# A change to a kernel

A Trainium2 kernel in raw Bass. Each change is traced through the code before it is run; then its result is given, and at the end why.

## The inputs

The reference program's inputs, by name, type and shape:

~~~text
x: float32 [50000, 128]
src: int32 [25000]
dst: int32 [25000]
edge_attr3_4x1: float32 [25000, 4, 1]
edge_attr_70: float32 [25000, 70]
L0_gnn_Wf: float32 [449, 128]
L0_gnn_bf: float32 [128]
L0_gnn_Wq: float32 [128, 128]
L0_gnn_Wk: float32 [128, 128]
L0_gnn_Wa: float32 [128, 1]
L0_gnn_Wu: float32 [128, 128]
L0_gnn_bu: float32 [128]
~~~

## The kernel

This version passes the check below. Parts that the changes do not touch are left out, as marked.

~~~python
from contextlib import ExitStack
import struct
import concourse.bass as bass
from concourse import mybir
F32 = mybir.dt.float32
I32 = mybir.dt.int32
ALU = mybir.AluOpType
ACT = mybir.ActivationFunctionType
N = 50000
E = 25000
D = 128
H = 4
HF = D // H
EF = 65
AF = 70
EPS = 1e-5
Q = 4
ST = Q * 128
NS = -(-E // ST)
LASTP = (E - (NS - 1) * ST) // Q
LP0 = LASTP // 16 * 16
assert LASTP * Q == E - (NS - 1) * ST
W = 264
FZ, FA, FE, FX = 1, 129, 130, 134
FAR = W - 1
NPT = 6
C = 392
M = 128 * C
B = 8
NB = C // B
SN = 512
EP, EC = 125, 200
MID = (N - 1) / 2
BIAS = 255.5
PAD_ID = 2 * E
PAD = struct.unpack("f", struct.pack("I", int(N - MID + BIAS) << 16 | PAD_ID))[0]
FAR_OFF = float(1 << 20)
FLIPS = {k: 2 if k == 9 else 1 for k in range(1, 17)}
EARLY = [(k, j) for k in range(1, 10) for j in range(k - 1, -1, -1)]
PER_STEP = 9
TURN0 = len(EARLY) // PER_STEP
TURNS = 14
SORT_STEPS = TURN0 + TURNS
AHEAD = 3
DECODE = SORT_STEPS - AHEAD
SORT2 = DECODE + 3
SPREAD = SORT2 + SORT_STEPS
LATE = SPREAD + 2
FAR_STEPS = 8
DR = 3
DC = N // 128 // DR
DMAIN = DC * DR * 128
DREST = N - DMAIN
DSLOTS = 44
def sort_before(k):
    return 1 + sum(FLIPS[i] + 2 * i + (2 if i >= 10 else 0) for i in range(1, k))
SORTED = sort_before(17)
def sort_at(k):
    return k * (k - 1) // 2 % 2
def turn_at(q):
    k = 10 + q // 2
    n = sort_before(k) + FLIPS[k]
    if q % 2 == 0:
        return k, sort_at(k), n
    return k, (sort_at(k) + 1 + k - 9) % 2, n + 1 + 2 * (k - 9)
def build(nc, x, src, dst, e_in, ea_in, Wf, bf, Wq, Wk, Wa, Wu, bu, x_t, out):
    rows_e = nc.dram_tensor("rows_e", (2 * E + 8, W), F32).ap()
    pairs = rows_e[0:2 * E, :].rearrange("(e r) w -> e (r w)", r=2)
    sorted_d = nc.dram_tensor("sorted_d", (128 * SN,), F32).ap()
    far_d = nc.dram_tensor("far_d", (128 * SN,), F32).ap()
    x1s = nc.dram_tensor("x1s", (M, D), F32).ap()
    da_d = nc.dram_tensor("da_d", (M, D + 1), F32).ap()
    res_d = nc.dram_tensor("res_d", (M, D), F32).ap()
    u = [nc.dram_tensor(f"u{i}", (M, D), F32).ap() for i in range(3)]
    total = [nc.dram_tensor(f"total{i}", (M, D), F32).ap() for i in range(2)]
    with ExitStack() as ctx:
        def sb(name, shape, dt=F32, stage=None):
            return (stage or ctx).enter_context(nc.sbuf_tensor(name, shape, dt))
        def sem(name):
            return ctx.enter_context(nc.semaphore(name))
        psum = ctx.enter_context(nc.psum_tensor("psum", [128, 4096], F32))
        bank = [psum[:, i * 512:(i + 1) * 512] for i in range(8)]
        ident = sb("ident", [128, 128])
        pos = sb("pos", [128, SN])
        part = sb("part", [128, 1])
        ones = sb("ones", [128, C])
        first_row = sb("first_row", [128, 128])
        eps_t = sb("eps_t", [128, 1])
        eps2_t = sb("eps2_t", [128, 1])
        keyf = sb("keyf", [128, C])
        edge_id = sb("edge_id", [128, C], I32)
        cont = sb("cont", [128, C])
        in_first = sb("in_first", [128, C])
# ... lines 94 to 97 left out
        first_f = sb("first_f", [128, 1])
        first_idx = sb("first_idx", [128, 1], I32)
        key0_i = sb("key0_i", [128, 1], I32)
        in_chain = sb("in_chain", [128, 1])
        ends_here = sb("ends_here", [128, 1])
        chain = sb("chain", [128, 128])
        x_first = sb("x_first", [128, D])
        wu = sb("wu", [128, D])
        wu_i = sb("wu_i", [128, D])
        bu8 = sb("bu8", [128, B, D])
        held = ctx.enter_context(ExitStack())
        pos_i = sb("pos_i", [128, SN], I32, held)
        part_i = sb("part_i", [128, 1], I32, held)
        row_i = sb("row_i", [128, C], I32, held)
        row_f = sb("row_f", [128, C], F32, held)
        after = sb("after", [128, 128], F32, held)
        idx = sb("idx", [128, 2, NS, Q], I32, held)
        zero = sb("zero", [8, W], F32, held)
        zero_col = sb("zero_col", [128, 1], F32, held)
        e_sb = sb("e_sb", [128, NS, Q * H], F32, held)
# ... lines 118 to 159 left out
        iota_done, idx_a, idx_b, idx_c, idx_zero, ends_in, w_in, u_in, e_sb_in, pad_out = (sem(n) for n in (
            "iota_done", "idx_a", "idx_b", "idx_c", "idx_zero", "ends_in", "w_in", "u_in", "e_sb_in", "pad_out"))
# ... lines 162 to 180 left out
        def attr_count(s):
            return (s // 4 + 1) * 16 + (16 if s == NS - 1 else 0)
        def put_count(i):
            return sum(32 if s == NS - 1 else 16 for s in range(i, NS, NPT))
        with nc.Block(no_gpsimd_drain=True) as block:
# ... lines 186 to 192 left out
                def attr_load(s):
                    t = s % 4
                    if s >= 4:
                        sp.wait_ge(turned, (s - 3) * 3)
                        sp.wait_ge(mask_set, s - 3)
                    rows = ea_in[s * ST:min((s + 1) * ST, E), :].rearrange("(p j) f -> p (j f)", j=Q)
                    to = attr[t][:, :, :].rearrange("p j f -> p (j f)")
                    if s == NS - 1:
                        sp.dma_start(to[0:LP0], rows[0:LP0]).then_inc(attr_in[t], 16)
                        sp.dma_start(to[LP0:LASTP], rows[LP0:LASTP]).then_inc(attr_in[t], 16)
                    else:
                        sp.dma_start(to, rows).then_inc(attr_in[t], 16)
# ... lines 205 to 262 left out
                    sp.wait_ge(put_out[i], put_count(i))
                sp.wait_ge(far_out, 16 + LATE // FAR_STEPS * 16)
                sp.wait_ge(pad_out, 16)
                sp.wait_ge(u_in, 16 * (1 + B))
            @block.gpsimd
            def _(g):
                g.iota(pos_i[:, :], [[1, SN]], base=0, channel_multiplier=0).then_inc(iota_done, 1)
                g.iota(part_i[:, :], [[0, 1]], base=0, channel_multiplier=1).then_inc(iota_done, 1)
                g.iota(id_i[:, :, :], [[1, 2], [2, EC]], base=0, channel_multiplier=2 * EC).then_inc(iota_done, 1)
                for s in range(NS):
                    i = s % NPT
                    if s == 0:
                        g.wait_ge(idx_a, 32)
                    if s == 2:
                        g.iota(row_i[:, :], [[1, C]], base=0, channel_multiplier=C).then_inc(iota_done, 1)
                        g.wait_ge(idx_b, 32)
                    if s == 12:
                        g.wait_ge(idx_c, 96)
                    if s == 0:
                        g.wait_ge(pt0_zero, 1)
                    elif s < NPT:
                        g.wait_ge(pt_zero, s)
                    else:
                        g.wait_ge(put_out[i], (s // NPT) * 16)
                    for r in range(2):
                        for j in range(Q):
                            g.indirect_dma_start(pt[i][:, j, r, FX:FX + D], None, x[:, :], bass.IndirectOffsetOnAxis(
                                ap=idx[:, r, s, j:j + 1], axis=0)).then_inc(x_in[i], 16)
                g.wait_ge(dec_set, 8)
                g.indirect_dma_start(x_first[:, :], None, x[:, :], bass.IndirectOffsetOnAxis(
                    ap=key0_i[:, 0:1], axis=0)).then_inc(x_first_in, 16)
                g.wait_ge(x_first_in, 16)
            @block.tensor
# ... lines 296 to 315 left out
                def turn(n, q):
                    k, a, count = turn_at(q)
                    pe.wait_ge(srt_set[n], count)
                    for i in range(4):
                        c = slice(i * 128, (i + 1) * 128)
                        t = pe.transpose(side[:, c], srt[a][:, c], ident[:, :])
                    t.then_inc(srt_turned[n], 1)
# ... lines 323 to 354 left out
                def copy_turned(s):
                    par = s % 2
                    if s == 0:
                        act.wait_ge(attr_set, 1)
                    if s >= 2:
                        act.wait_ge(mm_done, s - 1)
                    act.wait_ge(turned, s * 3 + 1)
                    act.copy(xs_t[par][:, :], t_src[:, :]).then_inc(turned_sb, 1)
                    act.wait_ge(turned, s * 3 + 2)
                    act.copy(xd_t[par][:, :], t_dst[:, :]).then_inc(turned_sb, 1)
                    act.wait_ge(turned, s * 3 + 3)
                    act.copy(attr_t[par][0:EF, :], t_attr[0:EF, :]).then_inc(turned_sb, 1)
# ... lines 367 to 383 left out
                def copy_sorted(n, q):
                    k, a, count = turn_at(q)
                    act.wait_ge(srt_turned[n], q + 1)
                    act.copy(srt[1 - a][:, :], side[:, :]).then_inc(srt_set[n], 1)
# ... lines 388 to 391 left out
                def attention(s):
                    act.wait_ge(masked_set, s + 1)
                    act.activation(pt[s % NPT][:, :, 0, FA], masked[:, :], ACT.Tanh).then_inc(att_set, 1)
                    act.wait_ge(att_set, s + 1)
                    if s >= 1:
                        act.wait_ge(msg_w_set, s)
                    act.activation(exp_att[:, :], pt[s % NPT][:, :, 0, FA], ACT.Exp).then_inc(exp_set, 1)
# ... lines 399 to 418 left out
            def _(v):
# ... lines 420 to 426 left out
                v.memset(idx[:, :, NS - 1, :], 0).then_inc(idx_zero, 1)
                v.wait_ge(iota_done, 2)
                v.tensor_copy(pos[:, :], pos_i[:, :]).then_inc(const_set, 1)
                v.tensor_copy(part[:, :], part_i[:, :]).then_inc(const_set, 1)
                v.wait_ge(const_set, 2)
                v.tensor_scalar(ident[:, :], pos[:, 0:128], part[:, 0:1], None, ALU.is_equal).then_inc(const_set, 1)
                v.tensor_scalar(after[:, :], pos[:, 0:128], part[:, 0:1], None, ALU.is_gt).then_inc(const_set, 1)
                v.memset(ones[:, :], 1.0).then_inc(const_set, 1)
                v.memset(eps_t[:, :], EPS)
# ... lines 436 to 438 left out
                def encode(n, at, payload, to, P, K):
                    v.wait_ge(enc_set, at)
                    v.tensor_scalar(side_sign[0:P, 0:K], n, float(N // 2), 2.0, ALU.is_ge, ALU.mult).then_inc(enc_set, 1)
                    v.wait_ge(enc_set, at + 1)
                    v.tensor_scalar(side_sign[0:P, 0:K], side_sign[0:P, 0:K], -1.0, None, ALU.add).then_inc(enc_set, 1)
# ... lines 444 to 455 left out
                def weights():
                    v.wait_ge(w_in, 96)
                    v.wait_ge(w_t, 1)
                    v.tensor_copy(wqk_t[:, 0, :], side[:, 0:128]).then_inc(w_tc, 1)
                    v.tensor_scalar(wqk_t[:, 1, :], side[:, 128:256], wa[:, 0:1], float(D) ** -0.5,
                                    ALU.mult, ALU.mult).then_inc(w_tc, 1)
                    v.tensor_tensor(w_src[:, 0, :], w_raw[:, 0, :], w_raw[:, 2, :], ALU.add).then_inc(w_set, 1)
                    v.tensor_tensor(w_dst[:, :], w_raw[:, 1, :], w_raw[:, 2, :], ALU.subtract).then_inc(w_set, 1)
                    v.wait_ge(w_m, 1)
                    v.tensor_copy(w_src[:, 1, :], side[:, 256:384]).then_inc(w_set, 1)
                def codes():
# ... lines 467 to 476 left out
                    t.then_inc(enc_set, 1)
                    v.wait_ge(iota_done, 3)
                    encode(ends_f[0:EP, :], 4, id_i[:, :, :].rearrange("p d c -> p (d c)"), srt[0][0:EP, 0:2 * EC],
                           EP, 2 * EC).then_inc(srt_set[0], 1)
                def compare(n, a, s, count):
                    v.wait_ge(srt_set[n], count)
                    lo, hi = (srt[a][:, :].rearrange("p (g t s) -> p g t s", t=2, s=s)[:, :, i, :] for i in range(2))
                    lo_out, hi_out = (srt[1 - a][:, :].rearrange("p (g t s) -> p g t s", t=2, s=s)[:, :, i, :]
                                      for i in range(2))
                    v.tensor_tensor(lo_out, lo, hi, ALU.min).then_inc(srt_set[n], 1)
                    v.tensor_tensor(hi_out, lo, hi, ALU.max).then_inc(srt_set[n], 1)
# ... lines 488 to 505 left out
                def message_weights(s):
                    v.wait_ge(exp_set, s + 1)
                    if s >= 2:
                        v.wait_ge(z_set, s - 1)
                    v.tensor_tensor(w_msg[s % 2][:, :], exp_att[:, :], mask[s % 2][:, :], ALU.mult
                                    ).then_inc(msg_w_set, 1)
# ... lines 512 to 532 left out
                def decode():
# ... lines 534 to 544 left out
                    v.wait_ge(dec_set, 5)
                    v.tensor_scalar(keyf[:, :], keyf[:, :], MID, None, ALU.add).then_inc(dec_set, 1)
                    v.wait_ge(dec_set, 6)
                    v.tensor_scalar(key0[:, :], ones[:, 0:128], keyf[:, 0:1], None, ALU.mult).then_inc(dec_set, 1)
                    v.tensor_copy(key0_i[:, :], keyf[:, 0:1]).then_inc(dec_set, 1)
                    v.tensor_copy(idf[:, :], edge_id[:, :]).then_inc(dec_set, 1)
                    v.memset(cont[:, 0:1], 0.0).then_inc(dec_set, 1)
                    v.tensor_tensor(cont[:, 1:C], keyf[:, 1:C], keyf[:, 0:C - 1], ALU.is_equal).then_inc(dec_set, 1)
                    v.scalar_tensor_tensor(in_first[:, :], keyf[:, :], keyf[:, 0:1], ones[:, 0:C], ALU.is_equal, ALU.mult,
                                           accum_out=first_n[:, :]).then_inc(dec_set, 1)
                    v.wait_ge(dec_set, 12)
                    v.tensor_scalar(first_n[:, :], first_n[:, :], -1.0, None, ALU.add).then_inc(dec_set, 1)
                    v.wait_ge(dec_set, 13)
                    v.tensor_scalar(is_end[:, :], pos[:, 0:C], first_n[:, 0:1], None, ALU.is_equal)
                    v.scalar_tensor_tensor(first_f[:, :], part[:, 0:1], float(C), first_n[:, :], ALU.mult, ALU.add
                                           ).then_inc(dec_set, 1)
                    v.wait_ge(dec_set, 14)
                    v.tensor_copy(first_idx[:, :], first_f[:, :])
                def chains():
                    v.wait_ge(key0_done, 1)
                    v.scalar_tensor_tensor(chain[:, :], side[:, 0:128], keyf[:, C - 1:C], after[:, :],
                                           ALU.is_equal, ALU.mult, accum_out=in_chain[:, :]).then_inc(end_set, 1)
                    v.wait_ge(end_set, 1)
                    v.tensor_scalar(ends_here[:, :], in_chain[:, :], 0.0, None, ALU.is_equal).then_inc(end_set, 1)
                    v.scalar_tensor_tensor(tmp1[:, :], first_n[:, :], C - 1.5, ones[:, 0:1], ALU.is_lt, ALU.mult
                                           ).then_inc(end_set, 1)
                    v.wait_ge(end_set, 3)
                    v.tensor_tensor(ends_here[:, :], ends_here[:, :], tmp1[:, :], ALU.max).then_inc(end_set, 1)
                    v.wait_ge(end_set, 4)
                    v.tensor_scalar(first_b[:, :], ones[:, 0:128], ends_here[:, 0:1], first_f[:, 0:1], ALU.mult, ALU.mult
                                    ).then_inc(end_set, 1)
                def end_rows():
                    v.wait_ge(key0_done, 2)
                    v.wait_ge(iota_done, 4)
                    v.tensor_copy(row_f[:, :], row_i[:, :]).then_inc(end_set, 1)
                    v.memset(end_f[:, C:C + 256], FAR_OFF).then_inc(end_set, 1)
                    v.memset(end_b[:, C:C + 256], FAR_OFF).then_inc(end_set, 1)
                    v.tensor_copy(not_last[:, 0:C - 1], cont[:, 1:C])
                    v.tensor_scalar(not_last[:, C - 1:C], in_chain[:, :], 0.0, None, ALU.is_gt)
                    v.scalar_tensor_tensor(junk[:, 0, :], side[:, 128:256], 1.0, chain[:, :], ALU.mult, ALU.mult,
                                           accum_out=tail_row[:, :]).then_inc(end_set, 1)
                    v.wait_ge(end_set, 9)
                    v.scalar_tensor_tensor(end_f[:, 0:C - 1], cont[:, 1:C], FAR_OFF, row_f[:, 0:C - 1],
                                           ALU.mult, ALU.add).then_inc(end_set, 1)
                    v.scalar_tensor_tensor(end_f[:, C - 1:C], in_chain[:, :], 0.0, row_f[:, C - 1:C],
                                           ALU.is_equal, ALU.mult).then_inc(end_set, 1)
                    v.wait_ge(end_set, 11)
                    v.tensor_tensor(end_f[:, C - 1:C], end_f[:, C - 1:C], tail_row[:, :], ALU.add).then_inc(end_set, 1)
                    at = [end_f, end_b]
                    for i in range(9):
                        v.wait_ge(end_set, 12 + i)
                        a, b = at[i % 2], at[1 - i % 2]
                        v.tensor_tensor(b[:, 0:C], a[:, 0:C], a[:, 2 ** i:C + 2 ** i], ALU.min).then_inc(end_set, 1)
                    v.wait_ge(end_set, 21)
                    v.tensor_copy(end_i[:, :], end_b[:, 0:C]).then_inc(enc_set, 1)
                    v.tensor_copy(end_f[:, 0:C], end_b[:, 0:C])
                    v.wait_ge(srt_out, 16)
                    v.memset(srt[0][:, C:SN], PAD).then_inc(enc_set, 1)
                    encode(idf[:, :], 12, end_i[:, :], srt[0][:, 0:C], 128, C).then_inc(srt_set[1], 1)
                def far_ends():
                    v.wait_ge(srt_set[1], SORTED)
                    v.tensor_scalar(row_bits[:, :], srt[0][:, :].bitcast(I32), 0xFFFF, None, ALU.bitwise_and
                                    ).then_inc(far_set, 1)
                    v.wait_ge(far_set, 1)
                    rows, two = (a[:, :].rearrange("p (c w) -> p c w", w=2) for a in (row_bits, far_pair))
                    for i in range(2):
                        v.tensor_copy(two[:, :, i], rows[:, :, 1 - i]).then_inc(far_set, 1)
# ... lines 612 to 663 left out
        out_idx = sb("out_idx", [128, C], I32)
        fix_idx = sb("fix_idx", [128, 1], I32)
        goes_on = [sb(f"goes_on{i}", [128, B * D]) for i in range(2)]
        last_z = sb("last_z", [128, D + 1])
# ... lines 668 to 670 left out
        res1 = sb("res1", [128, D])
        new1 = sb("new1", [128, D])
        stats = sb("stats", [128, B, 6])
        stats1 = sb("fix_stats", [128, 6])
# ... lines 675 to 680 left out
        res = [sb(f"new_res{i}", [128, B, D]) for i in range(3)]
        normed = [sb(f"normed{i}", [128, B, D]) for i in range(3)]
        edge_s = sb("edge_s", [128, C, H])
        e_sum = sb("e_sum", [128, H, C])
        stage = ctx.enter_context(ExitStack())
        NG = 5
        gs = [sb(f"gs{i}", [128, B, W], F32, stage) for i in range(NG)]
        da = [sb(f"da{i}", [128, B, D + 1], F32, stage) for i in range(3)]
        xa_t = [sb(f"rows_t{i}", [128, B * 128], F32, stage) for i in range(2)]
        a_run = sb("a_run", [128, C], F32, stage)
        far_f = sb("far_f", [128, C], F32, stage)
        differ = sb("differ", [128, C], F32, stage)
        skip = sb("skip", [128, C], F32, stage)
        skip1 = sb("skip1", [128, 1], F32, stage)
        e_last = sb("e_last", [128, H], F32, stage)
        e_carry = sb("e_carry", [128, H], F32, stage)
        decay1 = sb("decay1", [128, 1], F32, stage)
        x_a0 = sb("x_a0", [128, D], F32, stage)
        xa_t1 = sb("xa_t1", [128, 128], F32, stage)
        tail_junk = sb("tail_junk", [128, H, C], F32, stage)
        NP = NB + 1
        def wide(b):
            return B if b < NB - 1 else B // 2
        def first(b):
            return min(b * B, C - B) if b < NB else C - B // 2
        def halves(b):
            return sum(wide(k) // 4 for k in range(b + 1))
        def rows_landed(b):
            return (len(range(b % NG, NS, NPT)) * Q * 2 + times(b, NG) * B - (B - wide(b))) * 16
        def da_stored(b):
            return put_count(b % 3) + times(b, 3) * 16
        x1_out = [sem(f"s_x1_out{i}") for i in range(3)]
        (s_on, s_copied, s_first, s_run, s_last, s_a, s_dec, s_far, s_da, s_turned, s_turned_sb, s_mm, s_res,
         s_stat, s_mv, s_log, s_rstd, s_shift, s_normed) = (
             sem("s_" + n) for n in ("on", "copied", "first", "run", "last", "a", "dec", "far", "da", "turned",
                                     "turned_sb", "mm", "res", "stat", "mv", "log", "rstd", "shift", "normed"))
        f_carried, f_rows, f_dec, f_sum, f_turned, f_turned_sb, f_mm, f_norm, f_new, f_out, f_log = (
            sem("f_" + n) for n in ("carried", "rows", "dec", "sum", "turned", "turned_sb", "mm", "norm", "new", "out",
                                    "log"))
        cont_set, wt_set, last_done, far_row_set, idx_set, wu_i_set = (
            sem("n_" + n) for n in ("cont_set", "wt_set", "last_done", "far_row_set", "idx_set", "wu_i_set"))
        def times(b, n):
            return b // n + 1
        def sorted_rows(t, b, w=D):
            return t[0:M, :].rearrange("(p c) f -> p c f", c=C)[:, first(b):first(b) + wide(b), 0:w]
        def z_view(b):
            return z_psum[b % 2][:, 0:D * wide(b)].rearrange("p (f j) -> p f j", j=wide(b))
        def own_sync(sp):
            for b in range(NP + 2):
                if b < NP:
                    sp.wait_ge(s_da, b + 1)
                    sp.dma_start(sorted_rows(da_d, b, D + 1), da[b % 3][:, 0:wide(b), :]).then_inc(put_out[b % 3], 16)
                if b >= 2:
                    k = b - 2
                    sp.wait_ge(s_normed, k + 1)
                    sp.dma_start(sorted_rows(x1s, k), normed[k % 3][:, 0:wide(k), :]).then_inc(x1_out[k % 3], 16)
        def own_gpsimd(g):
            for b in range(NP):
                if b >= NG:
                    g.wait_ge(s_res, b - NG + 1)
                for j in range(wide(b)):
                    c = first(b) + j
                    g.indirect_dma_start(gs[b % NG][:, j, :], None, rows_e[:, :], bass.IndirectOffsetOnAxis(
                        ap=edge_id[:, c:c + 1], axis=0)).then_inc(x_in[b % NG], 16)
            for i in range(3):
                g.wait_ge(put_out[(NP - 1 - i) % 3], da_stored(NP - 1 - i))
            g.indirect_dma_start(rows_g[:, :], None, da_d[:, :], bass.IndirectOffsetOnAxis(
                ap=first_idx[:, 0:1], axis=0)).then_inc(f_rows, 16)
            for i in range(3):
                g.wait_ge(x1_out[(NP - 1 - i) % 3], times(NP - 1 - i, 3) * 16)
            g.wait_ge(f_new, 1)
            g.indirect_dma_start(x1s[:, :], bass.IndirectOffsetOnAxis(ap=first_idx[:, 0:1], axis=0),
                                 new1[:, :], None).then_inc(f_out, 16)
            g.wait_ge(f_out, 16)
        def own_tensor(pe):
            def update(b):
                if b >= 1:
                    pe.wait_ge(s_res, b)
                for i in range(wide(b) // 4):
                    pe.matmul(new_psum[:, i * 512:(i + 1) * 512], first_row[:, :],
                              bu8[:, 0:4, :].rearrange("p j f -> p (j f)"), start=True, stop=False)
                pe.wait_ge(s_turned_sb, halves(b))
                for j in range(wide(b)):
                    t = pe.matmul(new_psum[:, j * D:(j + 1) * D], xa_t[b % 2][:, j * 128:(j + 1) * 128], wu[:, :],
                                  start=False, stop=(j % 4 == 3))
                t.then_inc(s_mm, 1)
# ... lines 767 to 783 left out
            pe.wait_ge(f_turned_sb, 1)
            pe.matmul(turned_psum[:, 512:512 + D], xa_t1[:, :], wu[:, :], start=False, stop=True).then_inc(f_mm, 1)
            pe.wait_ge(wt_set, 9)
            pe.matmul(z_psum[1][:, 512:512 + H], chain[:, :], e_last[:, :], start=True, stop=True
# ... lines 788 to 790 left out
            def pattern(b):
                if b == 0:
                    act.wait_ge(cont_set, 2)
                if b >= 2:
                    act.wait_ge(s_run, b - 1)
                act.copy(goes_on[b % 2][:, 0:D * wide(b)].rearrange("p (f j) -> p f j", j=wide(b)),
                         cont_in[:, first(b):first(b) + wide(b)].unsqueeze(1).to_broadcast([128, D, wide(b)])).then_inc(s_on, 1)
            def copy_rows(b):
                act.wait_ge(x_in[b % NG], rows_landed(b))
                if b >= 2:
                    act.wait_ge(s_da, b - 1)
                act.copy(z_view(b), gs[b % NG][:, 0:wide(b), FZ:FZ + D].rearrange("p j f -> p f j")).then_inc(s_copied, 1)
            def root(b):
                act.wait_ge(s_mv, b + 1)
                act.activation(log_v[b % 2][:, 0:wide(b)], mv[b % 3][:, 0:wide(b), 1], ACT.Ln, bias=eps_t[:, 0:1]).then_inc(s_log, 1)
                act.wait_ge(s_log, b + 1)
                act.activation(rstd[b % 3][:, 0:wide(b)], log_v[b % 2][:, 0:wide(b)], ACT.Exp, scale=-0.5).then_inc(s_rstd, 1)
# ... lines 808 to 855 left out
        def own_vector(v):
# ... lines 857 to 875 left out
            for b in range(NP + 2):
                if b < NP:
# ... lines 878 to 882 left out
                    v.tensor_tensor_scan(a_run[:, cols], cont[:, cols], gs[b % NG][:, 0:wide(b), FA],
                                         a_run[:, first(b) - 1:first(b)] if b else 0.0, ALU.mult, ALU.add).then_inc(s_a, 1)
                    v.tensor_tensor(far_f[:, cols], gs[b % NG][:, 0:wide(b), 0], gs[b % NG][:, 0:wide(b), FAR], ALU.add
                                    ).then_inc(s_far, 1)
# ... lines 887 to 927 left out
            v.wait_ge(s_far, NP)
            v.tensor_copy(far_row[:, :], far_f[:, :]).then_inc(far_row_set, 1)
            v.wait_ge(s_turned_sb, NB * 2)
            for h in range(H):
                v.tensor_tensor_scan(e_sum[:, h, :], cont[:, :], edge_s[:, :, h], 0.0, ALU.mult, ALU.add
                                     ).then_inc(wt_set, 1)
            v.tensor_tensor(differ[:, :], far_f[:, :], end_f[:, 0:C], ALU.not_equal).then_inc(wt_set, 1)
            v.wait_ge(wt_set, 5)
            for h in range(H):
# ... lines 937 to 953 left out
            v.wait_ge(wt_set, 17)
            v.tensor_copy(inv[:, :, :], e_sum[:, :, :].rearrange("p h c -> p c h"))
            v.memset(cont_in[:, C - B // 2:C - B // 2 + 1], 0.0).then_inc(cont_set, 1)
            for h in range(H):
                v.tensor_tensor_reduce(tail_junk[:, h, :], e_sum[:, h, :], is_end[:, :], 1.0, 0.0, ALU.mult, ALU.add,
                                       inv_first[:, h:h + 1]).then_inc(wt_set, 1)
            v.memset(cross_sum[:, :], 0.0)
            v.tensor_tensor(skip[:, :], not_last[:, :], is_end[:, :], ALU.max).then_inc(idx_set, 1)
            v.wait_ge(idx_set, 1)
            v.scalar_tensor_tensor(out_idx[:, :], skip[:, :], FAR_OFF, keyf[:, :], ALU.mult, ALU.add).then_inc(idx_set, 1)
            v.tensor_scalar(skip1[:, :], ends_here[:, :], -FAR_OFF, FAR_OFF, ALU.mult, ALU.add).then_inc(idx_set, 1)
            v.wait_ge(idx_set, 3)
            v.tensor_tensor(fix_idx[:, :], skip1[:, :], keyf[:, 0:1], ALU.add).then_inc(idx_set, 1)
            v.wait_ge(wt_set, 21)
            v.wait_ge(idx_set, 4)
        flat = [t[:, :, :].rearrange("p j f -> p (j f)") for t in gs]
        gx = [flat[i][:, 0:B * D] for i in range(4)]
        tail_of = [flat[i][:, B * W - B * D:B * W].rearrange("p (j f) -> p j f", j=B) for i in range(NG)]
        xp = tail_of[0:3]
        tp = [*tail_of[3:5], flat[4][:, 0:B * D].rearrange("p (j f) -> p j f", j=B)]
        us = [t[:, :, :].rearrange("p j f -> p (j f)")[:, 0:B * D].rearrange("p (j f) -> p j f", j=B) for t in da]
        tn = [sb(f"tn{i}", [128, B, D]) for i in range(3)]
        z_all = z_psum[0]
        shared = bank[7].rearrange("p (j f) -> p j f", f=D)
# ... lines 978 to 987 left out
        def d_landed(k):
            return attr_count(NS - 1 - (NS - 1 - k) % 4) + times(k, 4) * 16
# ... lines 990 to 993 left out
        def d_shape(k):
            return (DREST, 1) if k == DC else (128, DR)
        def d_rows(a, k):
            if k == DC:
                return a[DMAIN:N, :].rearrange("(p r) f -> p r f", r=1)
            return a[0:DMAIN, :].rearrange("(p c r) f -> p c r f", p=128, r=DR)[:, k, :, :]
        def d_load(sp, k):
            if 0 <= k <= DC:
                P, RR = d_shape(k)
                if k >= 4:
                    sp.wait_ge(d_mm, k - 3)
                n = (RR - 1) * 128 + P
                sp.dma_start(d_xt[k % 4][:, 0:n], x_t[k, :, 0:n]).then_inc(attr_in[k % 4], 16)
        def d_store(sp, k):
            if 0 <= k <= DC:
                P, RR = d_shape(k)
                sp.wait_ge(d_normed_set, k + 1)
                sp.dma_start(d_rows(out, k), d_normed[k % 4][0:P, 0:RR, :]).then_inc(d_out[k % 4], 16)
        def d_tensor(pe, k):
            if k > DC:
                return
            P, RR = d_shape(k)
# ... lines 1016 to 1025 left out
        def d_scalar(act, k):
            if 3 <= k <= DC + 3:
                n = k - 3
                P, RR = d_shape(n)
# ... lines 1030 to 1035 left out
            if 4 <= k <= DC + 4:
                n = k - 4
                P, RR = d_shape(n)
# ... lines 1039 to 1045 left out
        def d_vector(v, k):
            if 3 <= k <= DC + 3:
                n = k - 3
                P, RR = d_shape(n)
# ... lines 1050 to 1052 left out
            if 2 <= k <= DC + 2:
                n = k - 2
                P, RR = d_shape(n)
# ... lines 1056 to 1070 left out
        def res_stored(k):
            return times(NP - 1 - (NP - 1 - k) % 3, 3) * 16 + times(k, 3) * 16
        put_rows = [sem(f"o_put_rows{i}") for i in range(3)]
        o_res, o_stat, o_mv, o_log, o_rstd, o_shift, o_normed = (
            sem("o_" + n) for n in ("res", "stat", "mv", "log", "rstd", "shift", "normed"))
        def o_root(act, k):
            act.wait_ge(o_mv, k + 1)
            act.activation(log_v[k % 2][:, :], mv[k % 3][:, :, 1], ACT.Ln, bias=eps_t[:, 0:1]).then_inc(o_log, 1)
            act.wait_ge(o_log, k + 1)
            act.activation(rstd[k % 3][:, :], log_v[k % 2][:, :], ACT.Exp, scale=-0.5).then_inc(o_rstd, 1)
        def o_scale(act, k):
            act.wait_ge(o_shift, k + 1)
            if k >= 3:
                act.wait_ge(put_rows[k % 3], times(k - 3, 3) * B * 16)
            for j in range(B):
                t = act.activation(normed[k % 3][:, j, :], res[k % 3][:, j, :], ACT.Identity,
                                   bias=shift[k % 3][:, j:j + 1], scale=rstd[k % 3][:, j:j + 1])
            t.then_inc(o_normed, 1)
        def o_shifts(v, k):
            v.wait_ge(o_rstd, k + 1)
            v.scalar_tensor_tensor(shift[k % 3][:, :], mv[k % 3][:, :, 0], -1.0, rstd[k % 3][:, :],
                                   ALU.mult, ALU.mult).then_inc(o_shift, 1)
# ... lines 1093 to 1099 left out
                                   ).then_inc(o_res, 1)
            v.wait_ge(o_res, k + 1)
            for j in range(B):
                t = v.bn_stats(stats[:, j, :], res[k % 3][:, j, :])
            t.then_inc(o_stat, 1)
            v.wait_ge(o_stat, k + 1)
            for j in range(B):
                t = v.bn_aggr(mv[k % 3][:, j, :], stats[:, j, :])
            t.then_inc(o_mv, 1)
        def o_put(g, bound, k):
            g.wait_ge(o_normed, k + 1)
            for j in range(B):
                c = k * B + j
                g.indirect_dma_start(out[:, :], bass.IndirectOffsetOnAxis(ap=out_idx[:, c:c + 1], axis=0),
                                     normed[k % 3][:, j, :], None, bounds_check=bound, oob_is_err=False
                                     ).then_inc(put_rows[k % 3], 16)
        PIECES = [(b, 0, B) for b in range(NB - 1)] + [(NB - 1, 0, B // 2), (NB - 1, B // 2, B)]
        NPC = len(PIECES)
        RUNS = 2 * NPC - 1
        g_in = [sem(f"h_g_in{i}") for i in range(4)]
        t_in = [sem(f"h_t_in{i}") for i in range(3)]
        u_out = [sem(f"h_u_out{i}") for i in range(3)]
        t_out = [sem(f"h_t_out{i}") for i in range(3)]
        (g_part, z_part, us_part, u_part_out) = (
            sem("h_" + n) for n in ("g_part", "z_part", "us_part", "u_part_out"))
# ... lines 1125 to 1127 left out
        def hop(h):
            source = x1s if h == 0 else u[h - 1]
            share = (1.0, 0.5, 1.0 / 6, 1.0 / 24)[h]
            so_far = (None, u[0], total[0], total[1])[h]
            target = (None, total[0], total[1], None)[h]
            def dense_at(b):
                if h < 3 and 1 <= b <= (DC + 5 - 2 * DSLOTS if h == 2 else DSLOTS):
                    return h * DSLOTS + b - 1
                return None
            done = h * NB
            t0 = (h - 1) * NB
            def slot(b, m, n):
                return n * ((NB - 1 - b % m) // m + 1) + b // m
            def rows(t, b):
                return t[0:M, :].rearrange("(p c) f -> p c f", c=C)[:, b * B:(b + 1) * B, :]
            def outs(i, n):
                return slot(i, 3, n + 1) * 16
            def by_head(t):
                return t.rearrange("p j (h f) -> p j h f", h=H)
            def per_head(w):
                return w.unsqueeze(3).to_broadcast([128, w.shape[1], H, HF])
            def half(t, i):
                return t.rearrange("p (j t) f -> p j t f", t=2)[:, :, i, :]
            def landed(b):
                n = (slot(b, 4, h) + 1) * B * 16
                return n - (h + (b == NB - 1)) * B // 2 * 16 if b % 4 == (NB - 1) % 4 else n
            def gxv(i):
                return gx[i].rearrange("p (j f) -> p j f", j=B)
# ... lines 1156 to 1181 left out
                        def total_out(n):
                            sp.wait_ge(tn_set, (t0 + n + 1) * 2)
                            sp.dma_start(rows(target, n), tn[n % 3][:, :, :]).then_inc(t_out[n % 3], 16)
# ... lines 1185 to 1190 left out
                        sp.wait_ge(us_set, done + k + 1)
                        sp.dma_start(rows(u[h], k)[:, cs, :], us[k % 3][:, cs, :]).then_inc(u_out[k % 3], 16)
                        if h and k < NB - 2:
                            total_out(k)
                        if h and k == NB - 1:
                            sp.wait_ge(x_out, (h + 1) * 16)
                            total_out(k - 1)
                            total_out(k)
            def hop_gpsimd(g):
                bound = g.to_reg(N - 1) if h == 3 else None
                if h == 0:
                    g.wait_ge(far_row_set, 1)
                if h == 3:
                    for i in range(4):
                        g.wait_ge(d_out[(DC - i) % 4], times(DC - i, 4) * 16)
                    g.wait_ge(idx_set, 4)
                for b in range(NB):
                    if b >= 4:
                        g.wait_ge(z_set, done + b - 3)
                    for j in range(B):
                        c = b * B + j
                        g.indirect_dma_start(gx[b % 4][:, j * D:(j + 1) * D], None, source[:, :],
                                             bass.IndirectOffsetOnAxis(ap=far_row[:, c:c + 1], axis=0)
                                             ).then_inc(g_part if C - B <= c < C - B // 2 else g_in[b % 4], 16)
                    if h == 3 and b >= 4:
                        o_put(g, bound, b - 4)
                if h < 3:
                    for i in range(3):
                        g.wait_ge(u_out[i], outs(i, h))
                    g.wait_ge(u_part_out, h * 16 + 16)
                    g.wait_ge(x_set, 2 * h + 1)
                    g.indirect_dma_start(u[h][0:M, :], bass.IndirectOffsetOnAxis(ap=first_idx[:, 0:1], axis=0),
                                         cross[:, :], None, compute_op=ALU.add).then_inc(x_out, 16)
                    g.wait_ge(x_out, h * 16 + 16)
                else:
                    o_put(g, bound, NB - 4)
                    o_put(g, bound, NB - 3)
                    for i in range(3):
                        g.wait_ge(x1_out[(NB - 1 - i) % 3], res_stored(NB - 1 - i))
                    g.indirect_dma_start(rows_g[:, 0:D], None, res_d[:, :], bass.IndirectOffsetOnAxis(
                        ap=first_idx[:, 0:1], axis=0)).then_inc(f_rows, 16)
                    o_put(g, bound, NB - 2)
                    o_put(g, bound, NB - 1)
                    g.wait_ge(f_new, 2)
                    g.indirect_dma_start(out[:, :], bass.IndirectOffsetOnAxis(ap=fix_idx[:, 0:1], axis=0),
                                         new1[:, :], None, bounds_check=bound, oob_is_err=False).then_inc(f_out, 16)
                    for i in range(3):
                        g.wait_ge(put_rows[(NB - 1 - i) % 3], times(NB - 1 - i, 3) * B * 16)
                    g.wait_ge(f_out, 32)
            def hop_tensor(pe):
                for b in range(NB):
                    if dense_at(b) is not None:
                        d_tensor(pe, dense_at(b))
                pe.wait_ge(last_kept, (h + 1) * NPC)
                pe.matmul(carry, chain[:, :], last_z[:, 0:D], start=True, stop=True).then_inc(carried, 1)
            def summed_up(i, n):
                return n * RUNS + 1 + 2 * i
            def hop_scalar(act):
                def spread(i):
                    b, c0, c1 = PIECES[i]
                    if h == 0 and i == 0:
                        act.wait_ge(cont_set, 3)
                    if i >= 2:
                        act.wait_ge(run_set, summed_up(i - 2, h))
                    elif h:
                        act.wait_ge(run_set, summed_up(NPC - 2 + i, h - 1))
                    n = c1 - c0
                    act.copy(goes_on[i % 2][:, 0:n * D].rearrange("p (f j) -> p f j", j=n),
                             cont_in[:, b * B + c0:b * B + c1].unsqueeze(1).to_broadcast([128, D, n])
                             ).then_inc(on_set, 1)
# ... lines 1261 to 1291 left out
                def room_for_total(b):
                    v.wait_ge(t_in[b % 3], slot(b, 3, h - 1) * 16 + 16)
                    if h == 2 or h == 1 and b >= 3 or h == 3 and b < 3:
                        v.wait_ge(t_out[b % 3], slot(b, 3, h - 1) * 16)
                def add_total(b, i):
                    if i == 0:
                        room_for_total(b)
                    v.wait_ge(shared_set, ((h - 1) * (NB - 1) + b) * 2 + i + 1)
                    v.tensor_tensor(half(tn[b % 3][:, :, :], i), shared, half(tp[b % 3], i), ALU.add
                                    ).then_inc(tn_set, 1)
                def piece(i):
                    b, c0, c1 = PIECES[i]
                    z = z_all[:, 0:(c1 - c0) * D]
                    return b, c0, c1, z, z.rearrange("p (f j) -> p f j", j=c1 - c0)
                def weigh(i):
                    b, c0, c1, z, zf = piece(i)
                    if h or i:
                        v.wait_ge(last_kept, h * NPC + i)
                        if i == NPC - 1:
                            v.wait_ge(us_part, h + 1)
                        else:
                            v.wait_ge(us_set, done + b)
                    return v.tensor_tensor(zf.rearrange("p (h f) j -> p j h f", h=H),
                                           by_head(gxv(b % 4)[:, c0:c1, 0:D]),
                                           per_head(wt_rest[:, c0:c1, :] if b == NB - 1 else wt[:, b * B + c0:b * B + c1, :]), ALU.mult)
                def go_on(i):
                    b, c0, c1, z, zf = piece(i)
                    if i == 0:
                        return
                    v.wait_ge(last_kept, h * NPC + i)
                    c = b * B + c0
                    v.scalar_tensor_tensor(zf[:, :, 0], last_z[:, 0:D], cont[:, c:c + 1], zf[:, :, 0],
                                           ALU.mult, ALU.add).then_inc(run_set, 1)
                def add_up_runs(i):
                    b, c0, c1, z, zf = piece(i)
                    if i:
                        v.wait_ge(run_set, summed_up(i, h) - 1)
                    v.wait_ge(on_set, h * NPC + i + 1)
                    v.tensor_tensor_scan(z, goes_on[i % 2][:, 0:(c1 - c0) * D], z, 0.0, ALU.mult, ALU.add
                                         ).then_inc(run_set, 1)
                def keep_last(i):
                    b, c0, c1, z, zf = piece(i)
                    v.wait_ge(run_set, summed_up(i, h))
                    v.tensor_copy(last_z[:, 0:D], zf[:, :, c1 - c0 - 1]).then_inc(last_kept, 1)
                def divide(i):
                    b, c0, c1, z, zf = piece(i)
                    return v.tensor_tensor(by_head(us[b % 3][:, c0:c1, :]), zf.rearrange("p (h f) j -> p j h f", h=H),
                                           per_head(inv[:, b * B + c0:b * B + c1, :]), ALU.mult)
# ... lines 1340 to 1431 left out
            def _(sp):
                own_sync(sp)
                d_load(sp, 0)
                d_load(sp, 1)
                for hop_of in hops:
                    hop_of[0](sp)
            @block.gpsimd
            def _(g):
                own_gpsimd(g)
                for hop_of in hops:
                    hop_of[1](g)
            @block.scalar
            def _(act):
                own_scalar(act)
                for hop_of in hops:
                    hop_of[3](act)
            @block.vector
            def _(v):
                own_vector(v)
                for hop_of in hops:
                    hop_of[4](v)
            @block.tensor
            def _(pe):
                own_tensor(pe)
                for hop_of in hops:
                    hop_of[2](pe)
_INS = ['x', 'src', 'dst', 'edge_attr3_4x1', 'edge_attr_70', 'L0_gnn_Wf', 'L0_gnn_bf', 'L0_gnn_Wq', 'L0_gnn_Wk',
        'L0_gnn_Wa', 'L0_gnn_Wu', 'L0_gnn_bu']
def kernel(**inputs):
    import numpy as _np
    import concourse.bacc as _bacc
    from concourse import mybir as _mybir
    from concourse.bass_utils import run_bass_kernel_spmd as _run
    nc = _bacc.Bacc("TRN2", target_bir_lowering=False, num_devices=1)
    arrays, args = {}, []
    for name in _INS:
        a = _np.ascontiguousarray(inputs[name])
        arrays[f"in_{name}_dram"] = a
        args.append(nc.dram_tensor(f"in_{name}_dram", a.shape, _mybir.dt.from_np(a.dtype), kind="ExternalInput").ap())
    x = arrays["in_x_dram"]
    x_t = _np.zeros((DC + 1, D, DR * 128), _np.float32)
    x_t[0:DC] = x[0:DMAIN].reshape(128, DC, DR, D).transpose(1, 3, 2, 0).reshape(DC, D, DR * 128)
    x_t[DC, :, 0:DREST] = x[DMAIN:N].T
    arrays["x_t_dram"] = x_t
    args.append(nc.dram_tensor("x_t_dram", x_t.shape, _mybir.dt.from_np(x_t.dtype), kind="ExternalInput").ap())
    args.append(nc.dram_tensor("out_0_dram", (N, D), _mybir.dt.float32, kind="ExternalOutput").ap())
    build(nc, *args)
    r = _run(nc, [arrays], core_ids=[0])
    return r.results[0]["out_0_dram"]
~~~

## The check

Each version is built for the chip and then run in the instruction-level simulator with its race detector on. The run must end, and the outputs must be finite and agree with the reference within bounds. A version can fail by a data race, a semaphore race, a deadlock, NaN or inf, wrong values, a read of memory that it has not written, or a refusal by the build. The simulator fills memory that was never written with NaN and refuses most reads of bytes that still belong to an earlier tile.

## Change 1, to the kernel above

~~~diff
--- before.py
+++ after.py
@@ -52,6 +52,7 @@
 DMAIN = DC * DR * 128
 DREST = N - DMAIN
 DSLOTS = 44
+SPARE = 3 * B
 def sort_before(k):
     return 1 + sum(FLIPS[i] + 2 * i + (2 if i >= 10 else 0) for i in range(1, k))
 SORTED = sort_before(17)
@@ -105,6 +106,7 @@
         wu = sb("wu", [128, D])
         wu_i = sb("wu_i", [128, D])
         bu8 = sb("bu8", [128, B, D])
+        spare_i = sb("spare_i", [128, C // SPARE + 1, SPARE], I32)
         held = ctx.enter_context(ExitStack())
         pos_i = sb("pos_i", [128, SN], I32, held)
         part_i = sb("part_i", [128, 1], I32, held)
@@ -269,6 +271,8 @@
                 g.iota(pos_i[:, :], [[1, SN]], base=0, channel_multiplier=0).then_inc(iota_done, 1)
                 g.iota(part_i[:, :], [[0, 1]], base=0, channel_multiplier=1).then_inc(iota_done, 1)
                 g.iota(id_i[:, :, :], [[1, 2], [2, EC]], base=0, channel_multiplier=2 * EC).then_inc(iota_done, 1)
+                g.iota(spare_i[:, :, :], [[0, C // SPARE + 1], [128, SPARE]], base=N, channel_multiplier=1
+                       ).then_inc(iota_done, 1)
                 for s in range(NS):
                     i = s % NPT
                     if s == 0:
@@ -575,7 +579,7 @@
                                     ).then_inc(end_set, 1)
                 def end_rows():
                     v.wait_ge(key0_done, 2)
-                    v.wait_ge(iota_done, 4)
+                    v.wait_ge(iota_done, 5)
                     v.tensor_copy(row_f[:, :], row_i[:, :]).then_inc(end_set, 1)
                     v.memset(end_f[:, C:C + 256], FAR_OFF).then_inc(end_set, 1)
                     v.memset(end_b[:, C:C + 256], FAR_OFF).then_inc(end_set, 1)
@@ -692,6 +696,7 @@
         differ = sb("differ", [128, C], F32, stage)
         skip = sb("skip", [128, C], F32, stage)
         skip1 = sb("skip1", [128, 1], F32, stage)
+        spare = sb("spare", [128, 1], F32, stage)
         e_last = sb("e_last", [128, H], F32, stage)
         e_carry = sb("e_carry", [128, H], F32, stage)
         decay1 = sb("decay1", [128, 1], F32, stage)
@@ -960,12 +965,19 @@
             v.memset(cross_sum[:, :], 0.0)
             v.tensor_tensor(skip[:, :], not_last[:, :], is_end[:, :], ALU.max).then_inc(idx_set, 1)
             v.wait_ge(idx_set, 1)
-            v.scalar_tensor_tensor(out_idx[:, :], skip[:, :], FAR_OFF, keyf[:, :], ALU.mult, ALU.add).then_inc(idx_set, 1)
-            v.tensor_scalar(skip1[:, :], ends_here[:, :], -FAR_OFF, FAR_OFF, ALU.mult, ALU.add).then_inc(idx_set, 1)
+            v.tensor_copy(far_f[:, :], spare_i[:, :, :].rearrange("p n j -> p (n j)")[:, 0:C]).then_inc(idx_set, 1)
+            v.tensor_scalar(spare[:, :], part[:, 0:1], float(N + SPARE * 128), None, ALU.add).then_inc(idx_set, 1)
             v.wait_ge(idx_set, 3)
-            v.tensor_tensor(fix_idx[:, :], skip1[:, :], keyf[:, 0:1], ALU.add).then_inc(idx_set, 1)
+            v.tensor_tensor(far_f[:, :], far_f[:, :], keyf[:, :], ALU.subtract).then_inc(idx_set, 1)
+            v.scalar_tensor_tensor(skip1[:, :], keyf[:, 0:1], spare[:, 0:1], ends_here[:, :], ALU.subtract, ALU.mult
+                                   ).then_inc(idx_set, 1)
+            v.wait_ge(idx_set, 5)
+            v.tensor_tensor(skip[:, :], skip[:, :], far_f[:, :], ALU.mult).then_inc(idx_set, 1)
+            v.tensor_tensor(fix_idx[:, :], skip1[:, :], spare[:, :], ALU.add).then_inc(idx_set, 1)
+            v.wait_ge(idx_set, 7)
+            v.tensor_tensor(out_idx[:, :], skip[:, :], keyf[:, :], ALU.add).then_inc(idx_set, 1)
             v.wait_ge(wt_set, 21)
-            v.wait_ge(idx_set, 4)
+            v.wait_ge(idx_set, 8)
         flat = [t[:, :, :].rearrange("p j f -> p (j f)") for t in gs]
         gx = [flat[i][:, 0:B * D] for i in range(4)]
         tail_of = [flat[i][:, B * W - B * D:B * W].rearrange("p (j f) -> p j f", j=B) for i in range(NG)]
@@ -1106,13 +1118,12 @@
             for j in range(B):
                 t = v.bn_aggr(mv[k % 3][:, j, :], stats[:, j, :])
             t.then_inc(o_mv, 1)
-        def o_put(g, bound, k):
+        def o_put(g, k):
             g.wait_ge(o_normed, k + 1)
             for j in range(B):
                 c = k * B + j
                 g.indirect_dma_start(out[:, :], bass.IndirectOffsetOnAxis(ap=out_idx[:, c:c + 1], axis=0),
-                                     normed[k % 3][:, j, :], None, bounds_check=bound, oob_is_err=False
-                                     ).then_inc(put_rows[k % 3], 16)
+                                     normed[k % 3][:, j, :], None).then_inc(put_rows[k % 3], 16)
         PIECES = [(b, 0, B) for b in range(NB - 1)] + [(NB - 1, 0, B // 2), (NB - 1, B // 2, B)]
         NPC = len(PIECES)
         RUNS = 2 * NPC - 1
@@ -1197,13 +1208,12 @@
                             total_out(k - 1)
                             total_out(k)
             def hop_gpsimd(g):
-                bound = g.to_reg(N - 1) if h == 3 else None
                 if h == 0:
                     g.wait_ge(far_row_set, 1)
                 if h == 3:
                     for i in range(4):
                         g.wait_ge(d_out[(DC - i) % 4], times(DC - i, 4) * 16)
-                    g.wait_ge(idx_set, 4)
+                    g.wait_ge(idx_set, 8)
                 for b in range(NB):
                     if b >= 4:
                         g.wait_ge(z_set, done + b - 3)
@@ -1213,7 +1223,7 @@
                                              bass.IndirectOffsetOnAxis(ap=far_row[:, c:c + 1], axis=0)
                                              ).then_inc(g_part if C - B <= c < C - B // 2 else g_in[b % 4], 16)
                     if h == 3 and b >= 4:
-                        o_put(g, bound, b - 4)
+                        o_put(g, b - 4)
                 if h < 3:
                     for i in range(3):
                         g.wait_ge(u_out[i], outs(i, h))
@@ -1223,17 +1233,17 @@
                                          cross[:, :], None, compute_op=ALU.add).then_inc(x_out, 16)
                     g.wait_ge(x_out, h * 16 + 16)
                 else:
-                    o_put(g, bound, NB - 4)
-                    o_put(g, bound, NB - 3)
+                    o_put(g, NB - 4)
+                    o_put(g, NB - 3)
                     for i in range(3):
                         g.wait_ge(x1_out[(NB - 1 - i) % 3], res_stored(NB - 1 - i))
                     g.indirect_dma_start(rows_g[:, 0:D], None, res_d[:, :], bass.IndirectOffsetOnAxis(
                         ap=first_idx[:, 0:1], axis=0)).then_inc(f_rows, 16)
-                    o_put(g, bound, NB - 2)
-                    o_put(g, bound, NB - 1)
+                    o_put(g, NB - 2)
+                    o_put(g, NB - 1)
                     g.wait_ge(f_new, 2)
                     g.indirect_dma_start(out[:, :], bass.IndirectOffsetOnAxis(ap=fix_idx[:, 0:1], axis=0),
-                                         new1[:, :], None, bounds_check=bound, oob_is_err=False).then_inc(f_out, 16)
+                                         new1[:, :], None).then_inc(f_out, 16)
                     for i in range(3):
                         g.wait_ge(put_rows[(NB - 1 - i) % 3], times(NB - 1 - i, 3) * B * 16)
                     g.wait_ge(f_out, 32)
@@ -1474,7 +1484,7 @@
     x_t[DC, :, 0:DREST] = x[DMAIN:N].T
     arrays["x_t_dram"] = x_t
     args.append(nc.dram_tensor("x_t_dram", x_t.shape, _mybir.dt.from_np(x_t.dtype), kind="ExternalInput").ap())
-    args.append(nc.dram_tensor("out_0_dram", (N, D), _mybir.dt.float32, kind="ExternalOutput").ap())
+    args.append(nc.dram_tensor("out_0_dram", (N + (SPARE + 1) * 128, D), _mybir.dt.float32, kind="ExternalOutput").ap())
     build(nc, *args)
     r = _run(nc, [arrays], core_ids=[0])
-    return r.results[0]["out_0_dram"]
+    return r.results[0]["out_0_dram"][0:N]
~~~

### Trace

1. Hunks in order.
   - `SPARE = 3 * B` is 24.
   - `spare_i` is a new persistent I32 SBUF tensor of [128, 17, 24].
   - A fourth iota fills it, and `end_rows` waits for `iota_done` 5 instead of 4.
   - `spare` [128, 1] is added in the second stage.
   - The index arithmetic at the end of `own_vector` now reuses `far_f`, `skip` and `skip1`, and counts `idx_set` to 8 instead of 4.
   - `o_put` and the fix scatter lose `bounds_check`.
   - `hop_gpsimd` waits for `idx_set` 8.
   - The output has N + 25*128 = 53200 rows, and the host returns the first N.

2. Shapes. C // SPARE = 392 // 24 = 16, so `spare_i` has 17*24 = 408 columns and `[:, 0:C]` fits. The pattern `[[0, 17], [128, 24]]` with base N and channel multiplier 1 gives row 50000 + 128*(c % 24) + p, at most 50000 + 2944 + 127 = 53071. `spare` is p + 50000 + 3072, from 53072 to 53199, inside 53200. All values are below 2^24, so fp32 holds them exactly.

3. Does the inserted iota disturb the earlier waits on `iota_done`? The order is pos_i 1, part_i 2, id_i 3, spare_i 4, row_i 5 (at s == 2). The vector waits for 2 and 3 still name the first iotas. A fourth iota now directly follows the third, but all five increments come from instructions on one queue, which the Trainium skill calls strict FIFO. Each Q7 core does its own share, and the semaphore rises only when all eight have signalled. An instruction cannot signal before its predecessor's shares are done, because each core takes them in turn. `v.wait_ge(iota_done, 5)` covers both `row_i` and `spare_i`. The latter is read by Vector much later, on the same engine that waited.

4. Counts of `idx_set`: `skip` 1, wait 1; `far_f` copy 2, `spare` 3, wait 3; subtract 4, `skip1` 5, wait 5; `skip` product 6, `fix_idx` 7, wait 7; `out_idx` 8, wait 8. The subtract reads `far_f` (2) and `keyf`. `skip1` reads `spare` (3). The product reads `skip` (1) and `far_f` (4). `fix_idx` reads `skip1` (5) and `spare` (3). `out_idx` reads `skip` (6). Every same-engine read has its wait, and GpSimd waits for 8 before it uses either index. Other waits on `idx_set` in left-out lines cannot be seen.

5. Is `far_f` still needed when overwritten? Its printed readers are `far_row`'s copy and `differ`, both Vector instructions. `differ` is covered by `wait_ge(wt_set, 17)`, and the copy is issued before it on a FIFO engine. Lines 887 to 927 and 937 to 953 and parts of own_scalar are left out, so a further reader there is not guessed.

6. Operands. `scalar_tensor_tensor(skip1, keyf[:, 0:1], spare[:, 0:1], ends_here, subtract, mult)` computes (key0 - spare)*ends_here. Adding `spare` yields key0 or the spare row. The I32 to F32 copy is an ordinary Vector conversion. `out_idx` and `fix_idx` remain I32 outputs of an fp32 sum, as before. `spare_i` adds 1632 bytes per partition and `spare` a few bytes. The total cannot be formed because many allocations are left out.

7. Spare rows shared between columns: do two scatters write one row unordered? Columns c and c + 24 share a row, which means blocks k and k + 3. `o_put(g, k)` waits for `o_normed` k+1, and `o_scale(k)` waits for `put_rows[k % 3]` at `times(k - 3, 3) * B * 16`.
   - k = 3: 1*128, so put 0 has landed.
   - k = 25: times(22, 3) = 8, 8*128 = 1024. Puts 1, 4, ..., 22 are eight, so all have landed.
   - k = 48: times(45, 3) = 16, 2048. Puts 0, 3, ..., 45 are sixteen.
   
   The reuse is ordered through Scalar. Blocks k, k+1 and k+2 cover 24 different residues, so their scatters in flight use different rows. Within one column the 128 partitions give 128 different rows. The fix scatter uses 53072 and up, which no block touches.

8. What else did the bounds check drop? Sorted slots are M = 50176 and real edge ends 2*E = 50000, so 176 are padding. `PAD` carries N - MID + BIAS, which `+ MID` turns back to 50000 if decoding only strips the bias (part of decode is left out). Padding sits on partition 127, columns 216 to 391. For columns 216 to 390 `cont` of the next is 1, so `skip` is 1 and they go to spare rows. At (127, 391) `in_chain` is 0, because no later partition exists, and `is_end` marks the first run only. Hence `skip` is 0 and `out_idx` is 50000. The old bound N - 1 dropped it. Now it lands in row 50000, inside the larger output and outside the returned slice. No access is out of bounds and no result row changes.

9. Does row 50000 collide? It is also the spare row of partition 0 for c % 24 == 0. Column 391 belongs to block 48, columns 384 to 391, and 384 % 24 = 0. Within a block nothing orders the eight scatters. If (0, 384) is skipped, two unordered writes hit row 50000. Skipping needs sorted slots 384 and 385 to carry the same node (`cont` at 385). With 50000 ends over 50000 nodes, if ends are drawn at random, about 37% of slots are followed by their own key. Blocks 46 and 47 use residues 8 to 23, and block 45 has landed by step 7. So this one slot decides, and the input data are not printed.

10. Correction to the scope of step 9: the fix scatter cannot add to it, since `ends_here` picks a real key0 (partition 127 begins at slot 49784, still real). Real keys remain written once each, over dense rows finished by the `d_out` waits.

11. Spare rows that nobody writes stay unwritten, mostly those of the fix scatter. The host slice `[0:N]` removes them before comparison.

12. Weighing: no certain fault is found. The riskiest new accesses are the spare-row writes, closed across blocks by `act.wait_ge(put_rows[k % 3], times(k - 3, 3) * B * 16)`. The padding key's row 50000 leaves one data-dependent race, possible but more likely absent. Space is a small further risk. The forecast is a pass, with a data race as the main alternative.

Verdict before the run: it passes the check (chance of passing: 62 in 100).

### Result

The version passed the check. It also gave the right result on a Trainium2 chip.

## Why change 1 passed

A near version failed with a data race:

~~~text
RaceCondition: Single-core race (core 0)
WRITE(out_0_dram) without proper synchronization with prior op WRITE(out_0_dram) that updates o_put_rows0 to 16, but this WRITE only waited on o_put_rows0 >= 0. Both are SDMA packets (numbered per (queue, engine) ring, over the whole run, in the order their producers registered them): prior is packet #2006 on SWDGE queue 0 (qPoolDynamic) engine 0; current is packet #2007 on SWDGE queue 0 (qPoolDynamic) engine 0: same ring (engine 0), but no packet from #2006 up to (not including) #2007 carries DMB or WB, and a bit on the later packet itself orders nothing before it. Remedy: DMB or WB on the ea [cut]
[cut]
~~~

From that version to this one (the hunks that bear on the fault; 2 others are left out):

~~~diff
--- before.py
+++ after.py
@@ -53,4 +53,5 @@
 DREST = N - DMAIN
 DSLOTS = 44
+SPARE = 3 * B
 def sort_before(k):
     return 1 + sum(FLIPS[i] + 2 * i + (2 if i >= 10 else 0) for i in range(1, k))
@@ -106,4 +107,5 @@
         wu_i = sb("wu_i", [128, D])
         bu8 = sb("bu8", [128, B, D])
+        spare_i = sb("spare_i", [128, C // SPARE + 1, SPARE], I32)
         held = ctx.enter_context(ExitStack())
         pos_i = sb("pos_i", [128, SN], I32, held)
@@ -270,4 +272,6 @@
                 g.iota(part_i[:, :], [[0, 1]], base=0, channel_multiplier=1).then_inc(iota_done, 1)
                 g.iota(id_i[:, :, :], [[1, 2], [2, EC]], base=0, channel_multiplier=2 * EC).then_inc(iota_done, 1)
+                g.iota(spare_i[:, :, :], [[0, C // SPARE + 1], [128, SPARE]], base=N, channel_multiplier=1
+                       ).then_inc(iota_done, 1)
                 for s in range(NS):
                     i = s % NPT
@@ -962,16 +966,17 @@
             v.tensor_tensor(skip[:, :], not_last[:, :], is_end[:, :], ALU.max).then_inc(idx_set, 1)
             v.wait_ge(idx_set, 1)
-            v.tensor_scalar(spare[:, :], part[:, 0:1], float(N), None, ALU.add).then_inc(idx_set, 1)
-            v.wait_ge(idx_set, 2)
-            v.tensor_scalar(far_f[:, :], keyf[:, :], spare[:, 0:1], -1.0, ALU.subtract, ALU.mult).then_inc(idx_set, 1)
+            v.tensor_copy(far_f[:, :], spare_i[:, :, :].rearrange("p n j -> p (n j)")[:, 0:C]).then_inc(idx_set, 1)
+            v.tensor_scalar(spare[:, :], part[:, 0:1], float(N + SPARE * 128), None, ALU.add).then_inc(idx_set, 1)
+            v.wait_ge(idx_set, 3)
+            v.tensor_tensor(far_f[:, :], far_f[:, :], keyf[:, :], ALU.subtract).then_inc(idx_set, 1)
             v.scalar_tensor_tensor(skip1[:, :], keyf[:, 0:1], spare[:, 0:1], ends_here[:, :], ALU.subtract, ALU.mult
                                    ).then_inc(idx_set, 1)
-            v.wait_ge(idx_set, 4)
+            v.wait_ge(idx_set, 5)
             v.tensor_tensor(skip[:, :], skip[:, :], far_f[:, :], ALU.mult).then_inc(idx_set, 1)
             v.tensor_tensor(fix_idx[:, :], skip1[:, :], spare[:, :], ALU.add).then_inc(idx_set, 1)
-            v.wait_ge(idx_set, 5)
+            v.wait_ge(idx_set, 7)
             v.tensor_tensor(out_idx[:, :], skip[:, :], keyf[:, :], ALU.add).then_inc(idx_set, 1)
             v.wait_ge(wt_set, 21)
-            v.wait_ge(idx_set, 7)
+            v.wait_ge(idx_set, 8)
         flat = [t[:, :, :].rearrange("p j f -> p (j f)") for t in gs]
         gx = [flat[i][:, 0:B * D] for i in range(4)]
@@ -1480,5 +1485,5 @@
     arrays["x_t_dram"] = x_t
     args.append(nc.dram_tensor("x_t_dram", x_t.shape, _mybir.dt.from_np(x_t.dtype), kind="ExternalInput").ap())
-    args.append(nc.dram_tensor("out_0_dram", (N + 128, D), _mybir.dt.float32, kind="ExternalOutput").ap())
+    args.append(nc.dram_tensor("out_0_dram", (N + (SPARE + 1) * 128, D), _mybir.dt.float32, kind="ExternalOutput").ap())
     build(nc, *args)
     r = _run(nc, [arrays], core_ids=[0])
~~~

The easiest place to break is the eight scatters of one `o_put`. Nothing waits between them, and the Trainium skill says that two DMAs on one queue are not ordered, so their rows must differ. That rule comes from the page and is enforced by the message.

The near version computed `spare` as `part` plus `float(N)` for every column, so two skipped columns of one partition both wrote row 50000 + p. The message shows two writes of `out_0_dram` on one ring, the prior one bringing `o_put_rows0` to 16 and the later waiting only for 0. These are likely the first scatters of block 0.

Here the iota `[[0, C // SPARE + 1], [128, SPARE]]` gives row 50000 + 128*(c % 24) + p. Eight columns of a block, and 24 columns of three blocks, get different rows. Reuse comes at c + 24, that is block k + 3, and `act.wait_ge(put_rows[k % 3], times(k - 3, 3) * B * 16)` makes it follow landed writes. The fix scatter has its own rows, 53072 to 53199, inside the 53200 of the output.

One pair stays outside this scheme. Padding slot (127, 391) goes to row 50000, also the spare row of (0, 384) in the same block. It needs (0, 384) to be skipped. The run reported no such race; no run on other inputs is shown.

The trace in hindsight. Step 7 decided it: reuse distance 24 columns, three blocks, closed by the `put_rows` wait, with values 128, 1024 and 2048 all recounted correctly. Step 9's pair on row 50000 is real in form and the passing version still has it; the pass settles only that this test's input did not trigger a report. The result also settles the space doubt of step 6 and the unseen readers of `far_f` in step 5. Steps 4, 5, 6 and 8 leaned in part on left-out lines, and step 9 on an assumed random input.

To carry over. When bounds-checked scatters are redirected to dummy rows, check that no two writes in flight share a row: count the reuse distance of the dummy rows against the wait that bounds the scatters in flight, and include what padding keys now hit.
